# A change to a kernel

A Trainium2 kernel in Tile. Each change is traced through the code before it is run; then its result is given, and at the end why.

## The inputs

From the reference program:

~~~python
kernel_name = 'mk_gnn_preln_d1_gnn_r8_ca77dd'
_drawn_inputs = setup_inputs
def setup_inputs(seed: int=0):
    np.random.seed(seed)
    _w = jnp.asarray
    def _rec_inputs():
        import jax
        import jax.numpy as jnp
        _gk = jax.random.key(seed)
        x = -0.000202 + 1 * jax.random.normal(jax.random.fold_in(_gk, 1), (6250, 128), jnp.float32)
        src = jax.random.randint(jax.random.fold_in(_gk, 2), (200000,), 0, 6250, jnp.int32)
        dst = jnp.minimum((6250 * jax.random.uniform(jax.random.fold_in(_gk, 3), (200000,)) ** 2.0).astype(jnp.int32), 49999)
        _o = jnp.argsort(dst, stable=True)
        src = src[_o]
        dst = dst[_o]
        edge_attr_20 = jax.random.uniform(jax.random.fold_in(_gk, 11), (200000, 20), jnp.float32, 0.0, 1)
        edge_weight1 = jax.random.uniform(jax.random.fold_in(_gk, 13), (200000, 1), jnp.float32, 0.0, 1)
        return (x, src, dst, edge_attr_20, edge_weight1)
    x, src, dst, edge_attr_20, edge_weight1 = _rec_inputs()
    def _L0_gnn_setup():
        import jax, jax.numpy as jnp
        import numpy as np
        N_ATOMS = 6250
        N_PAIRS = 200000
        F = 128
        NF = 128
        RBF = 20
        LOG2 = float(np.log(2.0))
        def shifted_softplus(x):
            return jax.nn.softplus(x) - LOG2
        key = jax.random.key(seed)
        ks = jax.random.split(key, 12)
        inv = lambda n: 1.0 / np.sqrt(n)
        return {'atomic_embedding': jax.random.normal(ks[0], (N_ATOMS, F), jnp.float32), 'pair_indices': jax.random.randint(ks[1], (2, N_PAIRS), 0, N_ATOMS, jnp.int32), 'f_ij': jax.random.uniform(ks[2], (N_PAIRS, RBF), jnp.float32), 'f_ij_cutoff': jax.random.uniform(ks[3], (N_PAIRS, 1), jnp.float32), 'W_in': jax.random.normal(ks[4], (F, NF), jnp.float32) * inv(F), 'W_f1': jax.random.normal(ks[5], (RBF, NF), jnp.float32) * inv(RBF), 'b_f1': jnp.zeros((NF,), jnp.float32), 'W_f2': jax.random.normal(ks[6], (NF, NF), jnp.float32) * inv(NF), 'b_f2': jnp.zeros((NF,), jnp.float32), 'W_o1': jax.random.normal(ks[7], (NF, F), jnp.float32) * inv(NF), 'b_o1': jnp.zeros((F,), jnp.float32), 'W_o2': jax.random.normal(ks[8], (F, F), jnp.float32) * inv(F), 'b_o2': jnp.zeros((F,), jnp.float32)}
    _L0_gnn_all = _L0_gnn_setup()
    _L0_gnn_in = {k: v for k, v in _L0_gnn_all.items() if k in ('W_in', 'W_f1', 'b_f1', 'W_f2', 'b_f2', 'W_o1', 'b_o1', 'W_o2', 'b_o2')}
    del _L0_gnn_all
    return {'x': x, 'src': src, 'dst': dst, 'edge_attr_20': edge_attr_20, 'edge_weight1': edge_weight1, 'L0_gnn_W_in': _L0_gnn_in['W_in'], 'L0_gnn_W_f1': _L0_gnn_in['W_f1'], 'L0_gnn_b_f1': _L0_gnn_in['b_f1'], 'L0_gnn_W_f2': _L0_gnn_in['W_f2'], 'L0_gnn_b_f2': _L0_gnn_in['b_f2'], 'L0_gnn_W_o1': _L0_gnn_in['W_o1'], 'L0_gnn_b_o1': _L0_gnn_in['b_o1'], 'L0_gnn_W_o2': _L0_gnn_in['W_o2'], 'L0_gnn_b_o2': _L0_gnn_in['b_o2']}
def setup_inputs(seed=0):
    import zlib
    import numpy as np
    out = dict(_drawn_inputs(seed))
    spreads = {'L0_gnn_b_f1': (0.0, 0.1),
     'L0_gnn_b_f2': (0.0, 0.1),
     'L0_gnn_b_o1': (0.0, 0.1),
     'L0_gnn_b_o2': (0.0, 0.1)}
    factors = {}
    for name, (base, spread) in spreads.items():
        noise = np.random.default_rng([zlib.crc32(name.encode()), seed]).standard_normal(out[name].shape)
        drawn = base * np.exp(spread * noise) if base else spread * noise
        out[name] = jnp.asarray(drawn.astype(out[name].dtype))
    for name, factor in factors.items():
        out[name] = (out[name] * factor).astype(out[name].dtype)
    return out
~~~

## The kernel

This version passes the check below. Parts that the changes do not touch are left out, as marked.

~~~python
from contextlib import ExitStack
import concourse.bass as bass
import concourse.tile as tile
from concourse import mybir
from concourse._compat import with_exitstack
F32 = mybir.dt.float32
BF16 = mybir.dt.bfloat16
I32 = mybir.dt.int32
I16 = mybir.dt.int16
F16 = mybir.dt.float16
AF = mybir.ActivationFunctionType
ALU = mybir.AluOpType
AX = mybir.AxisListType
PSUM = bass.MemoryType.PSUM
DRAM = bass.MemoryType.DRAM
SP = mybir.EngineType.SP
EPS = 1e-5
P = 128
SC = 1024
SEG = 512
GRP = 16
CAP = 32
OVC = 64
SLOTS = GRP * CAP + OVC
# ... lines 25 to 33 stand in the diff
LCAP = 7
ZK = 120
GK = 126
PREP_GAP = 9
TAIL_AHEAD = 5
WIN = 21
# ... lines 40 to 46 left out
TREL, TC, TLOC, TGRP = 120, 121, 124, 125
ZMAX = 60.0
@with_exitstack
def tile_gnn(ctx: ExitStack, tc: tile.TileContext, x, fB, fG, cT, cG, srcT, srcr, dstr, dstG, win_, wf1, bf1c, wf2, bias,
# ... lines 51 to 53 left out
    NP = x.shape[0]
    NB, RB, BE = fB.shape
    EP = NB * BE
# ... lines 57 to 59 left out
    NSC = EP // SC
    HALF = NSC // 2
    spread = big(NSC)
    NCH = -(-n_edges // P)
    NQ = -(-NCH // 4)
    NPT = NP // P
    groups = node_groups(NP)
    tgroups = [(g * 512, min(4, (NP - g * 512) // P)) for g in range(-(-NP // 512))]
# ... lines 68 to 70 left out
    GN = NP // GRP
# ... lines 72 to 75 left out
    kinds = plan(NQ)
    NI = len(kinds)
    dq, d = {}, 0
# ... lines 79 to 81 left out
    splain = [q for q in range(NI) if kinds[q] == "S"]
    plain = {q: n for n, q in enumerate(splain)}
    mpq = [q for q in range(NI) if kinds[q] == "G"]
# ... lines 85 to 92 stand in the diff
    LB, LE = listed(NS) if spread else (0, 0)
    CE = min(128, EP // P) if spread else EP // P
    CB = min(4 * NS + 64, EP // P) if spread else 0
    lend = splain[LE - 1] if LE else 0
# ... lines 97 to 108 left out
    cp = ctx.enter_context(tc.tile_pool(name="cp", bufs=1))
    dp = ctx.enter_context(tc.tile_pool(name="dp", bufs=1, space=DRAM))
    edge = ctx.enter_context(ExitStack())
    ld = edge.enter_context(tc.tile_pool(name="ld", bufs=3))
    wk = edge.enter_context(tc.tile_pool(name="wk", bufs=2))
    sp_ = edge.enter_context(tc.tile_pool(name="sp", bufs=4))
    ps = edge.enter_context(tc.tile_pool(name="ps", bufs=2, space=PSUM))
    accs = []
    for k in range(NACC):
        a_ = dp.tile([ACC_R + LR, P], F32, name=f"acc{k}")
        accs.append(a_)
    tab = dp.tile([NP * 3, P], BF16, name="tab")
    reld = dp.tile([NSC, SC], BF16, name="reld")
# ... lines 122 to 127 stand in the diff
    fmax = cp.tile([P, NBS + 2 * len(rounds)], F32, name="fmax")
    zcol = cp.tile([P, 4], F32, name="zcol")
    loads = {}
# ... lines 131 to 137 stand in the diff
    bf = wk.tile([P, P], F32, tag="dg", name="bf", bufs=1)
    bo2b = cp.tile([P, P], F32, name="bo2b")
    bo1_sb = cp.tile([P, 1], F32, name="bo1_sb")
    nbo1 = cp.tile([P, 1], F32, name="nbo1")
    srcT_sb = cp.tile([P, EP // P], I16, name="srcT_sb")
# ... lines 143 to 147 left out
    iotw = cp.tile([P, GN // 2 + SLOTS], F16, name="iot")
    iot = iotw[:, GN // 2:]
# ... lines 150 to 167 stand in the diff
    wgt2 = con[:, 2:3]
    trash = con[:, 3:4]
# ... lines 170 to 172 left out
    rowg = con[:, 16:17]
# ... lines 174 to 182 left out
    def rows(t, o, T):
        n = min(T, 2)
        return t[o:o + T * P, :].rearrange("(h p t) f -> p h (t f)", p=P, t=n)
    def wide(t, T):
        return t.rearrange("p (h t) f -> p h (t f)", t=min(T, 2))
    def nodes(t, o, T):
# ... lines 189 to 204 stand in the diff
        nc.vector.tensor_scalar(var[:, :T], mv[:, :T, 1], EPS, None, op0=ALU.add)
        pst[g] = {"mv": mv, "var": var}
    def prep_rs0(g):
        T = groups[g][1]
# ... lines 209 to 212 left out
    def prep_norm(g):
        o, T = groups[g]
        rs = wk.tile([P, 4], F32, tag="rs", name="rs", bufs=1)
        r0 = pst[g]["r0"]
        nc.vector.tensor_tensor(rs[:, :T], r0[:, :T], r0[:, :T], op=ALU.mult)
        nc.vector.tensor_tensor(rs[:, :T], rs[:, :T], pst[g]["var"][:, :T], op=ALU.mult)
        nc.vector.tensor_scalar(rs[:, :T], rs[:, :T], -0.5, 1.5, op0=ALU.mult, op1=ALU.add)
# ... lines 220 to 226 stand in the diff
        T = groups[g][1]
        hps = ps.tile([P, 4, P], F32, tag="B", name="hps", bufs=4)
        for t in range(T):
            nc.tensor.transpose(hps[:, t, :], pst[g]["xn"][:, t, :], idt)
        pst[g]["hps"] = hps
    def prep_relu(g):
        T = groups[g][1]
# ... lines 234 to 237 left out
        T = groups[g][1]
        xps = ps.tile([P, 4, P], F32, tag="B", name="xps", bufs=4)
# ... lines 240 to 243 left out
        T = groups[g][1]
# ... lines 245 to 248 left out
        T = groups[g][1]
# ... lines 250 to 253 left out
        T = groups[g][1]
        nc.scalar.copy(pst[g]["x3"][:, :T, 1], pst[g]["rm"][:, :T])
    def prep_x3(g):
        o, T = groups[g]
# ... lines 258 to 262 left out
        o, T = groups[g]
# ... lines 264 to 267 left out
        t_ = ld.tile([P, FE], F32, tag="fb", name="fb", bufs=2)
# ... lines 269 to 287 left out
    def load_s(k):
        qs = splain[2 * k:2 * k + 2]
# ... lines 290 to 305 left out
    def windows(q):
        s, j = divmod(dq[q], 2)
        _, regs = nc.values_load_multi_w_load_instructions(
            base_i[s % HALF:s % HALF + 1, s // HALF, 2 * j:2 * j + 2], engines=[SP], min_val=0, max_val=caps[s],
# ... lines 310 to 316 stand in the diff
    def s1_pe(q):
        z = ps.tile([P, 512], F32, tag="A", name="z", bufs=4)
        if kinds[q] == "S":
# ... lines 320 to 322 left out
            nc.tensor.matmul(z, wsg[:ZK], mp[q]["tb"][:ZK], start=True, stop=True)
# ... lines 324 to 334 left out
    def s1_oh(q):
# ... lines 336 to 338 left out
        if j == 0:
            rb = loads[k][1]
            oh = wk.tile([P, 512], BF16, tag="oh", name="oh")
# ... lines 342 to 346 left out
    def sb_load(k):
        qs = splain[2 * k:2 * k + 2]
        t_ = ld.tile([P, 2 * SEG], I16, tag="sb", name="sb", bufs=3)
# ... lines 350 to 360 left out
    def s1_eq(q):
# ... lines 362 to 364 left out
        eq = wk.tile([P, 4, P], F32, tag="eq", name="eq", bufs=3)
# ... lines 366 to 372 left out
    def l_eq(k):
        n = 2 * k
        eq = wk.tile([P, 8, P], BF16, tag="eq", name="eql", bufs=3)
# ... lines 376 to 378 left out
    def l_count(g):
        t = ps.tile([P, 512], F32, tag="B", name="lcnt", bufs=4)
        for k in range(2):
            eq = lst.pop(("eq", 2 * g + k))
# ... lines 383 to 401 left out
        t = ps.tile([P, 512], F32, tag="B", name="lpre", bufs=4)
# ... lines 403 to 407 left out
        row = sp_.tile([P, 4 * SW], F32, tag="lrow", name="lrow", bufs=1)
        nc.vector.tensor_scalar(row, j, pre, None, op0=ALU.add)
        oh = sp_.tile([P, P + LCAP + 1], BF16, tag="loh", name="loh", bufs=1)
        nc.vector.tensor_scalar(oh[:, :P + LCAP], iotl, pre, None, op0=ALU.is_equal)
        bad = sp_.tile([P, 4 * SW], F32, tag="lbad", name="lbad", bufs=1)
        nc.vector.tensor_scalar(bad, row, float(P), None, op0=ALU.is_gt)
        nc.vector.scalar_tensor_tensor(bad, j, float(LCAP), bad, op0=ALU.is_gt, op1=ALU.max)
        nc.vector.tensor_scalar(row, row, float(l_base(w) - 1), None, op0=ALU.add)
        nc.vector.scalar_tensor_tensor(j, row, trash, bad, op0=ALU.subtract, op1=ALU.mult)
        nc.vector.tensor_tensor(row, row, j, op=ALU.subtract)
        nc.vector.tensor_tensor(row, row, dup, op=ALU.mult)
# ... lines 419 to 426 left out
        t = wk.tile([P, 4 * SW], BF16, tag="pr", name="lsel", bufs=1)
# ... lines 428 to 435 left out
        t = ps.tile([P, 512], F32, tag="B", name="lid", bufs=4)
        oh, two = lst.pop(("oh", w)), lst.pop(("two", w))
# ... lines 438 to 444 left out
        t_ = wk.tile([P, NACC, P], F32, tag="pt", name="lm")
# ... lines 446 to 452 left out
        dg = wk.tile([P, P], F32, tag="h", name="ldg", bufs=1)
# ... lines 454 to 456 left out
        eq = wk.tile([P, P], F32, tag="dg", name="leq", bufs=1)
        nc.vector.tensor_scalar(eq, mp["L", j].pop("row")[:, :P], idl[:, j:j + 1], None, op0=ALU.is_equal)
        mp["L", j]["eq"] = eq
    def l_sum(j):
        t = ps.tile([P, 512], F32, tag="B", name="lsum", bufs=4)
        for k in range(NACC):
            nc.tensor.matmul(t[:, :P], mp["L", j]["eq"], lst["m", j][:, k], start=(k == 0), stop=(k == NACC - 1))
        nc.tensor.matmul(t[:, P:P + 1], mp["L", j]["eq"], wgt, start=True, stop=True)
# ... lines 465 to 472 left out
        nc.vector.scalar_tensor_tensor(jd[:, 1:2], mp["L", j]["os"][:, P:P + 1], wgt2, jd[:, 0:1], op0=ALU.is_lt,
                                       op1=ALU.mult)
# ... lines 475 to 478 left out
        xg = ps.tile([P, 4, P], F32, tag="A", name="xg", bufs=4)
        W = ps.tile([P, 4, P], F32, tag="A", name="W", bufs=4)
# ... lines 481 to 487 left out
                nc.tensor.matmul(xg[:, c, :], st[q]["oh"][a:a + NR, c * P:(c + 1) * P], wn[a:a + NR, c // 2, :],
                                 start=True, stop=True)
# ... lines 490 to 494 left out
                    nc.tensor.matmul(xg[:, c, :], oh[:GK, c * P:(c + 1) * P], mp[q]["wg"][:GK], start=True, stop=True)
# ... lines 496 to 500 left out
                    nc.tensor.matmul(xg[h:h + OVC, k // 2, :], oh[:GK, k * OVC:(k + 1) * OVC], mp[g]["wg"][:GK],
                                     start=True, stop=True)
# ... lines 503 to 536 left out
            pp = ps.tile([P, 2, 256], F32, tag="B", name="pp", bufs=4)
# ... lines 538 to 540 left out
                    nc.tensor.matmul(pp[:, c, :129], st[q]["eq"][:, k, :], m[:, k, :129], start=True, stop=True)
            st[q]["p"].append(pp)
    def s3_copy(q, h):
        n = min(2, xchunks(q) - 2 * h)
        if h == 0:
            st[q]["s"] = sp_.tile([P, 4, 132], F32, tag="s", name="s")
# ... lines 547 to 582 left out
    def scatter(s, ji, rows=ACC_R):
        k = acc_of(sc_n[0])
        sc_n[0] += 1
        nc.gpsimd.indirect_dma_start(out=accs[k][:rows, :], out_offset=bass.IndirectOffsetOnAxis(ap=ji, axis=0), in_=s,
                                     in_offset=None, compute_op=ALU.add)
# ... lines 588 to 615 stand in the diff
        o = ps_t.rearrange("p (j c) -> p j c", c=4 * w)
# ... lines 617 to 619 left out
    def rank_count(r):
        n = rk[r]["n"]
        t = ps.tile([P, 512], F32, tag="B", name="rkp", bufs=4)
        before_me(t[:, :n * GRP], rk[r]["G"].rearrange("p x g -> p (x g)"), GRP)
# ... lines 624 to 635 stand in the diff
        t = ps.tile([P, 512], F32, tag="B", name="rko", bufs=4)
        before_me(t[:, :rk[r]["n"]], rk[r]["ov"], 1)
        rk[r]["po"] = t
    def rank_slot(r):
# ... lines 640 to 660 stand in the diff
                                    op0=ALU.is_equal)
        mp.setdefault(q, {})["pm"] = pm
# ... lines 663 to 708 stand in the diff
        return 4 * min(4, len(rounds[r]) - 4 * h)
    gf = {}
# ... lines 711 to 717 stand in the diff
        k = NBS + 2 * r + h
        nc.vector.tensor_reduce(fmax[:, k:k + 1], gf[r, h]["f"][:, :hn(r, h)], axis=AX.XY, op=ALU.max,
# ... lines 720 to 722 left out
        t_ = wk.tile([P, 16, P], BF16, tag="ged", name="ged")
# ... lines 724 to 735 left out
    def g_4(r, h):
        n = hn(r, h)
        t_ = gf[r, h]["ged"]
        nc.vector.tensor_tensor(t_[:, :n, 5 * RB:6 * RB], gf[r, h].pop("fr")[:, :n], t_[:, :n, 3 * RB:4 * RB],
# ... lines 740 to 748 stand in the diff
        ed = inputs_of(q)
        for c in range(4):
            nc.tensor.matmul(t, ed[:, c], mp[q]["pm"][:, c, :GRP * CAP], start=(c == 0), stop=(c == 3))
        mp[q]["q"] = t
    def perm_out(q):
        tb = wk.tile([P, 512], BF16, tag="tb", name="tb", bufs=2)
# ... lines 755 to 761 stand in the diff
            ed = inputs_of(p)
            for c in range(4):
                nc.tensor.matmul(t[:, h * OVC:(h + 1) * OVC], ed[:, c], mp[p]["pm"][:, c, GRP * CAP:], start=(c == 0),
# ... lines 765 to 784 stand in the diff
        mp[q]["col"] = t
        if q in xqi:
# ... lines 787 to 795 stand in the diff
        eng = nc.vector.tensor_copy if q in xqi else nc.scalar.copy
        eng(cg.rearrange("p c k -> p (c k)"), mp[q].pop("col")[:, :16])
        mp[q]["cg"] = cg
    def x_eq(q):
        n = xchunks(q)
        cg = mp[q]["cg"]
        eq = wk.tile([P, 4, P], F32, tag="eq", name="eq", bufs=3)
# ... lines 803 to 808 left out
        t = ps.tile([P, 512], F32, tag="B", name="orow", bufs=4)
        nc.tensor.matmul(t[:, :P], onesf, mp[q]["dg"], start=True, stop=True)
# ... lines 811 to 817 left out
    def part_1(q):
        pr = wk.tile([P, 4, 3, P], BF16, tag="mst", name="mst", bufs=PARTS)
        nc.scalar.copy(pr[:, :, 0], high(st[q]["m"]))
        mp[q]["ms"] = pr
    def part_r(q):
        r = wk.tile([P, 4, P], F32, tag="xc", name="pr", bufs=3)
        m = st[q]["m"]
        nc.vector.tensor_tensor(r, m, high(m), op=ALU.subtract)
        st[q]["r"] = r
# ... lines 827 to 838 stand in the diff
    def unit_pe(r, s):
        ts = []
# ... lines 841 to 847 stand in the diff
                    v = slice(g * CAP, (g + 1) * CAP)
                    nc.tensor.matmul(ts[g][:, :GN], mp[q]["ms"][v, s, k], mp[q]["oh"][v],
                                     start=(q == qs[0] and k == 0), stop=(q == qs[-1] and k == 2))
# ... lines 851 to 878 left out
        t_ = ld.tile([P, 4 * CQ], F32, tag="cb", name="cb", bufs=2)
# ... lines 880 to 882 left out
        t_ = wk.tile([P, b - a], I32, tag="mst", name="srci", bufs=PARTS)
# ... lines 884 to 891 left out
    with tc.manual_schedule():
# ... lines 893 to 927 left out
        for gx_ in gxs:
# ... lines 929 to 938 stand in the diff
            nc.vector.tensor_copy(p[:, 0], src)
            nc.vector.tensor_tensor(r, src, p[:, 0], op=ALU.subtract)
# ... lines 941 to 946 left out
        def rel(s, lo, hi, tag, **kw):
# ... lines 948 to 952 left out
            rel_f = wk.tile([HALF, hi - lo], F32, tag="ged" if s == 0 else "eq", name="rel_f", bufs=2 if s == 0 else 3)
# ... lines 954 to 994 left out
        for i in range(2):
            m_ = cp.tile([P, 4, 132], F32, name=f"m{i}")
# ... lines 997 to 1003 stand in the diff
        nc.vector.tensor_copy(seli, tsel.to_broadcast([P, P]))
        nc.vector.tensor_copy(selc[:, 2:3], tsel)
        nc.vector.tensor_copy(selc[:, 1:2], idt[:, TLOC:TLOC + 1])
# ... lines 1007 to 1017 left out
        def at(i, point, fn, *a):
            hooks.setdefault((i, point), []).append((fn, a))
        def run(i, point):
            for fn, a in hooks.pop((i, point), []):
                fn(*a)
# ... lines 1023 to 1080 left out
        mid = clear(NI // 2, busy) - 6 if spread else 0
# ... lines 1082 to 1086 left out
        def late_bias():
# ... lines 1088 to 1090 left out
            bps = ps.tile([P, 4, P], F32, tag="B", name="bps", bufs=4)
# ... lines 1092 to 1102 left out
            t_ = ps.tile([P, 512], F32, tag="B", name="gps", bufs=4)
# ... lines 1104 to 1112 left out
            t_ = ps.tile([P, 512], F32, tag="B", name="lps", bufs=4)
# ... lines 1114 to 1122 left out
        def r0_tp(g):
            T = tgroups[g][1]
            tp = ps.tile([P, 4, P], F32, tag="B", name="rtp", bufs=4)
            for t in range(T):
                nc.tensor.transpose(tp[:, t, :], pst["r", g][:, t, :], idt)
            pst["p", g] = tp
        def r0_add(g):
# ... lines 1130 to 1140 stand in the diff
            at(k, "PE2", bound_sum)
            at(k + 1, "D0", bound_max)
            k = clear(NI - 1, busy)
# ... lines 1144 to 1146 left out
        else:
            for fn in (bound_abs, bound_sum, bound_max):
                at(0, "D0", fn)
            for fn in (large_own, large_any, large_all):
                at(NI + 1, "D0", fn)
# ... lines 1152 to 1160 stand in the diff
            r0_at = i
            at(i - 2, "L", r0_load, g)
            at(i, "PE2", r0_tp, g)
            at(i + 1, "D0", r0_add, g)
# ... lines 1165 to 1185 stand in the diff
                at(t - 6, "D2", g_4, r, h)
                at(t - 5, "A1", g_5, r, h)
        for k in range(1, -(-NS // 2)):
# ... lines 1189 to 1223 left out
        if LE:
            for k in range(NACC):
                for j in range(ZL):
                    at((0, 3, 6, 9)[k] + j + 1, "L", zero_list, k, j)
        for q in mpq:
            at(q - 5, "L", load_g, q)
# ... lines 1230 to 1249 stand in the diff
            at(k, "PE2", s3_pe, q)
            at(k + 1, "A0", s3_copy, q, 0)
            at(k + 1, "A0", s3_copy, q, 1)
            at(k + 1, "DM", s3_idx, q)
# ... lines 1254 to 1272 stand in the diff
                s1_oh(i)
            run(i, "D1")
# ... lines 1275 to 1288 left out
            if 0 <= i - 4 < NI and plainq(i - 4):
                s3_ji(i - 4)
# ... lines 1291 to 1296 stand in the diff
            if 0 <= i - 3 < NI and plainq(i - 3):
                s3_idx(i - 3)
# ... lines 1299 to 1317 left out
    nc.vector.tensor_reduce(dmax, dropT, axis=AX.X, op=ALU.max)
# ... lines 1319 to 1321 left out
    fps = ps.tile([1, 8], F32, tag="A", name="fps", bufs=4)
# ... lines 1323 to 1332 left out
    with tc.For_i(0, redo, 1):
# ... lines 1334 to 1341 left out
        with tc.For_i(0, trips, 1) as ci:
# ... lines 1343 to 1365 left out
            ft = wk.tile([P, P], BF16, tag="oh", name="fft")
# ... lines 1367 to 1390 left out
            z = ps.tile([P, P], F32, tag="A", name="fz", bufs=4)
# ... lines 1392 to 1398 left out
            W = ps.tile([P, P], F32, tag="A", name="fW", bufs=4)
# ... lines 1400 to 1404 left out
            eq = wk.tile([P, P], F32, tag="eq", name="feq", bufs=3)
            nc.vector.tensor_tensor(eq, sb, scol.to_broadcast([P, P]), op=ALU.is_equal)
            pp = ps.tile([P, 132], F32, tag="B", name="fpp", bufs=4)
            nc.tensor.matmul(pp[:, :129], eq, m[:, :129], start=True, stop=True)
            s = wk.tile([P, P], F32, bufs=1, tag="dg", name="fs")
# ... lines 1410 to 1418 left out
    la = ctx.enter_context(tc.tile_pool(name="la", bufs=TAIL_AHEAD + 2))
    tk = ctx.enter_context(tc.tile_pool(name="tk", bufs=3))
    pt = ctx.enter_context(tc.tile_pool(name="pt", bufs=2, space=PSUM))
    with tc.manual_schedule():
        tl = {}
        TG = len(tgroups)
# ... lines 1425 to 1468 left out
        def t_y(g):
# ... lines 1470 to 1472 left out
            tl[g]["y"] = y
        def t_out(g):
# ... lines 1475 to 1481 stand in the diff
                n = min(T, 2)
                for h in range(T // n):
# ... lines 1484 to 1487 left out
                                          y[:full, h * n:(h + 1) * n])
                    if rest:
# ... lines 1490 to 1495 stand in the diff
        for j in range(-1, TG + 4):
            if TAIL_AHEAD <= j + TAIL_AHEAD < TG:
# ... lines 1498 to 1514 left out
def sorted_quads(nq):
    qs, q = [], MP0
    while q < nq - MPEND:
        qs.append(q)
        q += MPGAPS[(len(qs) - 1) % len(MPGAPS)]
# ... lines 1520 to 1534 stand in the diff
def listed(ns):
# ... lines 1536 to 1543 stand in the diff
    return i
def node_groups(n):
# ... lines 1546 to 1548 left out
    return n_sc >= 64
# ... lines 1550 to 1557 stand in the diff
def prep_end(g):
    busy = all_busy(8 * PREP_GAP * (g + 8))
    return clear(prep_start(g) + 2, busy) + 1
def base_caps(n, n_sc):
    groups = node_groups(n)
    kinds = plan(2 * n_sc)
    at, d, s = {}, 0, []
# ... lines 1565 to 1575 left out
    ends = [prep_end(g) for g in range(len(groups))] if big(n_sc) else []
# ... lines 1577 to 1594 left out
    be = 4 * SC
# ... lines 1596 to 1636 left out
    idt = np.eye(P).astype(np.float32)
# ... lines 1638 to 1660 left out
def kernel(**inputs):
# ... lines 1662 to 1667 left out
    for name, a in _layout(inputs).items():
        a = np.ascontiguousarray(a)
        arrays[f"in_{name}_dram"] = a
        args.append(nc.dram_tensor(f"in_{name}_dram", a.shape, mybir.dt.from_np(a.dtype), kind="ExternalInput").ap())
    args.append(nc.dram_tensor("out_0_dram", (n_nodes, P), F32, kind="ExternalOutput").ap())
# ... lines 1673 to 1676 left out
~~~

## The check

Each version is built for the chip and then run in the instruction-level simulator with its race detector on. The run must end, and the outputs must be finite and agree with the reference within bounds. A version can fail by a data race, a semaphore race, a deadlock, NaN or inf, wrong values, a read of memory that it has not written, or a refusal by the build. The simulator fills memory that was never written with NaN and refuses most reads of bytes that still belong to an earlier tile. Tile gives a tile its slot at its first write; tiles of one tag take their slots in the order in which the code first writes them, while other ready work may be reordered; a deadlock over slots is found when the kernel is built.

## Change 1, to the kernel above

~~~diff
--- before.py
+++ after.py
@@ -25,9 +25,11 @@
 MP0 = 8
 MPGAPS = (2, 2, 2, 2, 2, 2, 2, 3)
 MPEND = 1
-RND = 8
-PARTS = 11
-UNITS = (3, 7, 9, 11)
+BAT = 8
+RND = 12
+PARTS = 16
+BULK = 4
+MAGIC = 12582912.0
 SW = 16
 LEARLY = 8
 LLATE = 16
@@ -85,8 +87,10 @@
     mpi = {q: n for n, q in enumerate(mpq)}
     xqs = [q for q in range(NI) if kinds[q] == "X"]
     xqi = {q: n for n, q in enumerate(xqs)}
-    rounds = [mpq[r:r + RND] for r in range(0, len(mpq), RND)]
-    units = unit_its(rounds)
+    rounds = [mpq[r:r + BAT] for r in range(0, len(mpq), BAT)]
+    urounds = [mpq[r:r + RND] for r in range(0, len(mpq), RND)]
+    uslots = unit_slots(rounds, urounds)
+    units = {i for us in uslots for i in us}
     busy = grouped_its(rounds) | units
     NS = len(splain)
     NBS = -(-NS * SEG // BE)
@@ -122,6 +126,7 @@
     src16 = dp.tile([NSC, SC], I16, name="src16")
     fsd = dp.tile([NBS, 3, RB * BE], BF16, name="fsd")
     fone = dp.tile([3, RB, P], BF16, name="fone")
+    rowd = dp.tile([len(kinds), 512], BF16, name="rowd")
     base_d = dp.tile([NSC, SC // WSEG], I32, name="base_d")
     dropd = dp.tile([P, EP // P], BF16, name="dropd")
     con = cp.tile([P, 20], F32, name="con")
@@ -131,7 +136,6 @@
     st = {}
     fst = {}
     idt = cp.tile([P, P], F32, name="idt")
-    x_sb = cp.tile([P, NPT, P], F32, name="x_sb")
     win_sb = cp.tile([P, P], F32, name="win_sb")
     w1f = wk.tile([K1, P], F32, tag="a", name="w1f")
     w2 = cp.tile([P, P], F32, name="w2")
@@ -150,18 +154,15 @@
     tri = cp.tile([P, P], BF16, name="tri")
     onesb = cp.tile([P, P], BF16, name="onesb")
     onesf = cp.tile([P, P], F32, name="onesf")
-    thr = cp.tile([P, GRP - 1], F32, name="thr")
-    ge = cp.tile([P, 4 * RND, GRP + 1], BF16, name="ge")
     dropT = cp.tile([P, EP // P], BF16, name="dropT")
     bf1 = cp.tile([P, 1], F32, name="bf1")
-    selr = cp.tile([P, P], BF16, name="selr")
     seli = cp.tile([P, P], BF16, name="seli")
     selc = cp.tile([P, 4], BF16, name="selc")
     lowb = cp.tile([P, P], BF16, name="lowb")
     mx = cp.tile([P, 4, 132], F32, name="mx")
     gxs = []
     for i in range(2):
-        gx_ = cp.tile([P, 4 * RND, 8], BF16, name=f"gx{i}")
+        gx_ = cp.tile([P, 4 * BAT * BULK, 8], BF16, name=f"gx{i}")
         gxs.append(gx_)
     rowid = con[:, 0:1]
     wgt = con[:, 1:2]
@@ -189,16 +190,18 @@
         return t[:, o:o + T * P].rearrange("f (h p t) -> f h t p", p=P, t=min(T, 2))
     def tiles(t, T):
         return t[:, :T].rearrange("f (h t) p -> f h t p", t=min(T, 2))
+    pst = {}
     def xt_load(g):
         o, T = groups[g]
-        nc.sync.dma_start(wide(x_sb[:, o // P:o // P + T], T), rows(x, o, T))
-    pst = {}
+        t_ = ld.tile([P, 2, P], F32, tag="xt", name="xt", bufs=2)
+        nc.sync.dma_start(wide(t_[:, :T], T), rows(x, o, T))
+        pst["x", g] = t_
     def prep_stat(g):
         o, T = groups[g]
         bn = wk.tile([P, 4, 6], F32, tag="bn", name="bn", bufs=1)
         mv = wk.tile([P, 4, 2], F32, tag="mv", name="mv", bufs=1)
         for t in range(T):
-            nc.vector.bn_stats(bn[:, t], x_sb[:, o // P + t])
+            nc.vector.bn_stats(bn[:, t], pst["x", g][:, t])
         for t in range(T):
             nc.vector.bn_aggr(mv[:, t], bn[:, t])
         var = wk.tile([P, 4], F32, tag="var", name="var", bufs=1)
@@ -220,7 +223,7 @@
         nc.vector.tensor_tensor(rs[:, :T], rs[:, :T], r0[:, :T], op=ALU.mult)
         xn = wk.tile([P, 2, P], F32, tag="rm", name="xn", bufs=1)
         for t in range(T):
-            nc.vector.tensor_scalar(xn[:, t], x_sb[:, o // P + t], pst[g]["mv"][:, t, 0:1], rs[:, t:t + 1],
+            nc.vector.tensor_scalar(xn[:, t], pst["x", g][:, t], pst[g]["mv"][:, t, 0:1], rs[:, t:t + 1],
                                     op0=ALU.subtract, op1=ALU.mult)
         pst[g]["xn"] = xn
     def prep_tp(g):
@@ -310,7 +313,7 @@
             skip_runtime_bounds_check_because="clamped on the chip to [0, top]")
         return regs
     def load_g(q):
-        wg = ld.tile([P, P], BF16, tag="wg", name="wg", bufs=RND + 4)
+        wg = ld.tile([P, P], BF16, tag="wg", name="wg", bufs=BAT + 3)
         for c, r in enumerate(windows(q)):
             nc.sync.dma_start(wg[c * NR:(c + 1) * NR], tab[bass.ds(r * 3, NR), :])
         mp.setdefault(q, {})["wg"] = wg
@@ -588,28 +591,26 @@
     rk = {}
     mp = {}
     def rank_group(r):
-        qs = mpq[RND * r:RND * r + RND]
+        qs = mpq[BAT * r:BAT * r + BAT]
         nc4 = 4 * len(qs)
-        srcf = wk.tile([P, 4 * RND], F32, tag="srcf", name="srcf", bufs=1)
-        o = 4 * (NS + RND * r)
-        nc.vector.tensor_copy(srcf[:, :nc4], srcT_sb[:, o:o + nc4])
+        srcf = wk.tile([P, 4 * BAT], F32, tag="srcf", name="srcf", bufs=1)
+        o = 4 * (NS + BAT * r)
+        nc.vector.tensor_scalar(srcf[:, :nc4], srcT_sb[:, o:o + nc4], float(GN // 2), None, op0=ALU.subtract)
         srcf = srcf[:, :nc4]
-        n = [P, nc4, GRP - 1]
-        nc.vector.tensor_tensor(ge[:, :nc4, 1:GRP], srcf.unsqueeze(2).to_broadcast(n),
-                                thr.unsqueeze(1).to_broadcast(n), op=ALU.is_ge)
-        G = wk.tile([P, 4 * RND, GRP], BF16, tag="G", name="G", bufs=1)
-        nc.vector.tensor_tensor(G[:, :nc4], ge[:, :nc4, :GRP], ge[:, :nc4, 1:], op=ALU.subtract)
-        rk[r] = {"G": G[:, :nc4], "n": nc4, "qs": qs, "srcf": srcf}
+        cnt = wk.tile([P, 4 * BAT], F32, tag="cnt", name="cnt", bufs=1)[:, :nc4]
+        nc.vector.tensor_scalar(cnt, srcf, 1.0 / GN, 0.5 / GN, op0=ALU.mult, op1=ALU.add)
+        nc.vector.tensor_scalar(cnt, cnt, MAGIC, MAGIC, op0=ALU.add, op1=ALU.subtract)
+        n = [P, nc4, GRP]
+        G = wk.tile([P, 4 * BAT, GRP], BF16, tag="G", name="G", bufs=1)
+        nc.vector.tensor_tensor(G[:, :nc4], iot[:, :GRP].unsqueeze(1).to_broadcast(n),
+                                cnt.unsqueeze(2).to_broadcast(n), op=ALU.is_equal)
+        rk[r] = {"G": G[:, :nc4], "n": nc4, "qs": qs, "srcf": srcf, "cnt": cnt}
     def rank_local(r):
-        nc4, srcf = rk[r]["n"], rk[r]["srcf"]
-        cnt = wk.tile([P, 4 * RND], F32, tag="cnt", name="cnt", bufs=1)
-        nc.vector.tensor_reduce(cnt[:, :nc4], ge[:, :nc4, 1:GRP], axis=AX.X, op=ALU.add)
-        loc = wk.tile([P, 4 * RND], F32, tag="loc", name="loc", bufs=1)
-        nc.vector.scalar_tensor_tensor(loc[:, :nc4], cnt[:, :nc4], float(-GN), srcf, op0=ALU.mult, op1=ALU.add)
-        gx = gxs[r % 2]
-        nc.vector.tensor_scalar(gx[:, :nc4, TLOC - ZK], loc[:, :nc4], float(-(GN // 2)), None, op0=ALU.add)
-        nc.vector.tensor_copy(gx[:, :nc4, TGRP - ZK], cnt[:, :nc4])
-        rk[r]["cnt"] = cnt[:, :nc4]
+        nc4 = rk[r]["n"]
+        gx = gx_of(r)
+        nc.vector.scalar_tensor_tensor(gx[:, :, TLOC - ZK], rk[r]["cnt"], float(-GN), rk[r]["srcf"], op0=ALU.mult,
+                                       op1=ALU.add)
+        nc.scalar.copy(gx[:, :, TGRP - ZK], rk[r]["cnt"])
     def before_me(ps_t, src, w):
         n = src.shape[1]
         nc.tensor.matmul(ps_t, tri, src, start=True, stop=False)
@@ -624,12 +625,12 @@
         rk[r]["ps"] = t
     def rank_own(r):
         n = rk[r]["n"]
-        pr = wk.tile([P, 4 * RND, GRP], F32, tag="eq", name="pr", bufs=3)[:, :n]
+        pr = wk.tile([P, 4 * BAT, GRP], F32, tag="eq", name="pr", bufs=3)[:, :n]
         nc.vector.tensor_tensor(pr, rk[r]["ps"][:, :n * GRP].rearrange("p (x g) -> p x g", g=GRP), rk[r]["G"],
                                 op=ALU.mult)
-        rank = wk.tile([P, 4 * RND], F32, tag="rank", name="rank", bufs=1)[:, :n]
+        rank = wk.tile([P, 4 * BAT], F32, tag="rank", name="rank", bufs=1)[:, :n]
         nc.vector.tensor_reduce(rank, pr, axis=AX.X, op=ALU.add)
-        ov = wk.tile([P, 4 * RND], BF16, tag="ov", name="ov", bufs=1)[:, :n]
+        ov = wk.tile([P, 4 * BAT], BF16, tag="ov", name="ov", bufs=1)[:, :n]
         nc.vector.tensor_scalar(ov, rank, float(CAP), None, op0=ALU.is_ge)
         rk[r]["rank"], rk[r]["ov"] = rank, ov
     def rank_over(r):
@@ -640,21 +641,21 @@
         n = rk[r]["n"]
         po = rk[r]["po"][:, :n]
         ov = rk[r]["ov"]
-        a = wk.tile([P, 4 * RND], F32, tag="ra", name="ra", bufs=1)[:, :n]
+        a = wk.tile([P, 4 * BAT], F32, tag="ra", name="ra", bufs=1)[:, :n]
         nc.vector.scalar_tensor_tensor(a, rk[r]["cnt"], float(CAP), rk[r]["rank"], op0=ALU.mult, op1=ALU.add)
-        t = wk.tile([P, 4 * RND], F32, tag="rt", name="rt", bufs=1)
+        t = wk.tile([P, 4 * BAT], F32, tag="rt", name="rt", bufs=1)
         tn = t[:, :n]
         nc.vector.scalar_tensor_tensor(tn, po, float(GRP * CAP), a, op0=ALU.add, op1=ALU.subtract)
         nc.vector.tensor_tensor(tn, tn, ov, op=ALU.mult)
         nc.vector.tensor_tensor(a, a, tn, op=ALU.add)
         nc.vector.scalar_tensor_tensor(tn, po, float(OVC), ov, op0=ALU.is_ge, op1=ALU.mult)
-        pos = wk.tile([P, 4 * RND], F32, tag="pos", name="pos")
+        pos = wk.tile([P, 4 * BAT], F32, tag="pos", name="pos")
         nc.vector.scalar_tensor_tensor(pos[:, :n], tn, 4096.0, a, op0=ALU.mult, op1=ALU.add)
-        o = 4 * (NS + RND * r)
+        o = 4 * (NS + BAT * r)
         nc.vector.tensor_copy(dropT[:, o:o + n], tn)
         rk[r] = {"pos": pos}
     def perm_oh(q):
-        r, j = divmod(mpi[q], RND)
+        r, j = divmod(mpi[q], BAT)
         pm = wk.tile([P, 4, SLOTS], BF16, tag="pm", name="pm")
         for c in range(4):
             nc.vector.tensor_scalar(pm[:, c], iot[:, :SLOTS], rk[r]["pos"][:, 4 * j + c:4 * j + c + 1], None,
@@ -663,46 +664,50 @@
     def high(t):
         return t.bitcast(BF16)[:, :, 1::2]
     gi = {}
-    def g_index(r):
-        n = len(rounds[r])
-        d = dq[rounds[r][0]]
-        dg = ld.tile([P, 4 * RND], I32, tag="gd", name="gd", bufs=2)
-        nc.sync.dma_start(dg[:, :4 * n], dstG[:, 4 * RND * r:4 * RND * r + 4 * n])
-        cg = ld.tile([P, 4 * RND], F32, tag="gc", name="gc", bufs=2)
-        nc.sync.dma_start(cg[:, :4 * n], cG[:, 4 * RND * r:4 * RND * r + 4 * n])
-        bx = ld.tile([P, 4 * RND], I32, tag="gb", name="gb", bufs=2)
-        m = 4 * n - 2
-        nc.sync.dma_start(bx[:, :m], base_d.rearrange("s k -> (s k)")[2 * d:2 * d + m].unsqueeze(0)
-                          .to_broadcast([P, m]))
-        gi[r] = dg, cg, bx
-    def g_rel(r):
-        n = len(rounds[r])
-        dg, _, bx = gi[r]
-        rl = wk.tile([P, 4 * RND], F32, tag="ra", name="grel", bufs=1)[:, :4 * n]
-        fa = wk.tile([P, 4 * RND], F32, tag="rt", name="gfar", bufs=1)[:, :4 * n]
-        four = lambda t: t.rearrange("p (j w c) -> p j w c", w=2, c=2)
+    def gx_of(r):
+        o = 4 * BAT * (r % BULK)
+        return gxs[r // BULK % 2][:, o:o + 4 * len(rounds[r])]
+    def g_index(b):
+        rs = range(b * BULK, min((b + 1) * BULK, len(rounds)))
+        n = sum(len(rounds[r]) for r in rs)
+        o = 4 * BAT * BULK * b
+        dg = ld.tile([P, 4 * BAT * BULK], I32, tag="gd", name="gd", bufs=1)
+        nc.sync.dma_start(dg[:, :4 * n], dstG[:, o:o + 4 * n])
+        cg = ld.tile([P, 4 * BAT * BULK], F32, tag="gc", name="gc", bufs=1)
+        nc.sync.dma_start(cg[:, :4 * n], cG[:, o:o + 4 * n])
+        bx = ld.tile([P, 4 * BAT * BULK], I32, tag="gb", name="gb", bufs=1)
+        for r in rs:
+            d = dq[rounds[r][0]]
+            m = 4 * len(rounds[r]) - 2
+            k = 4 * BAT * (r % BULK)
+            nc.sync.dma_start(bx[:, k:k + m], base_d.rearrange("s k -> (s k)")[2 * d:2 * d + m].unsqueeze(0)
+                              .to_broadcast([P, m]))
+        gi[b] = dg, cg, bx, n
+    def four(t, n):
+        return t[:, :4 * n].rearrange("p (j w c) -> p j w c", w=2, c=2)
+    def g_rel(b):
+        dg, _, bx, n = gi[b]
+        rl = wk.tile([P, 4 * BAT * BULK], F32, tag="grel", name="grel", bufs=1)
+        fa = wk.tile([P, 4 * BAT * BULK], F32, tag="gfar", name="gfar", bufs=1)
         for w in range(2):
-            b = bx.rearrange("p (j x) -> p j x", x=4)[:, :n, w]
-            nc.vector.tensor_tensor(four(rl)[:, :, w], four(dg[:, :4 * n])[:, :, w],
-                                    b.unsqueeze(2).to_broadcast([P, n, 2]), op=ALU.subtract)
-        nc.vector.tensor_scalar(fa, rl, 0.0, None, op0=ALU.is_lt)
-        nc.vector.scalar_tensor_tensor(fa, rl, float(WIN), fa, op0=ALU.is_ge, op1=ALU.add)
-        nc.vector.scalar_tensor_tensor(rl, fa, 16384.0, rl, op0=ALU.mult, op1=ALU.add)
-        gx = four_gx(r)
+            v = bx.rearrange("p (j x) -> p j x", x=4)[:, :n, w]
+            nc.vector.tensor_tensor(four(rl, n)[:, :, w], four(dg, n)[:, :, w], v.unsqueeze(2).to_broadcast([P, n, 2]),
+                                    op=ALU.subtract)
+        rn, fn = rl[:, :4 * n], fa[:, :4 * n]
+        nc.vector.tensor_scalar(fn, rn, 0.0, None, op0=ALU.is_lt)
+        nc.vector.scalar_tensor_tensor(fn, rn, float(WIN), fn, op0=ALU.is_ge, op1=ALU.add)
+        nc.vector.scalar_tensor_tensor(rn, fn, 16384.0, rn, op0=ALU.mult, op1=ALU.add)
+        gx = gxs[b % 2][:, :4 * n, 0].rearrange("p (j w c) -> p j w c", w=2, c=2)
         for w in range(2):
-            nc.vector.tensor_scalar(gx[:, :, w], four(rl)[:, :, w], float(1 + WIN * w), None, op0=ALU.add)
-    def four_gx(r):
-        n = len(rounds[r])
-        return gxs[r % 2][:, :4 * n, 0].rearrange("p (j w c) -> p j w c", w=2, c=2)
-    def g_cut(r):
-        n = 4 * len(rounds[r])
-        _, cg, _ = gi.pop(r)
-        gx = gxs[r % 2]
+            nc.vector.tensor_scalar(gx[:, :, w], four(rl, n)[:, :, w], float(1 + WIN * w), None, op0=ALU.add)
+    def g_cut(b):
+        _, cg, _, n = gi.pop(b)
+        gx, cg = gxs[b % 2][:, :4 * n], cg[:, :4 * n]
         k = TC - ZK
-        nc.vector.tensor_copy(gx[:, :n, k], cg[:, :n])
-        nc.vector.tensor_tensor(cg[:, :n], cg[:, :n], gx[:, :n, k], op=ALU.subtract)
-        nc.vector.tensor_copy(gx[:, :n, k + 1], cg[:, :n])
-        nc.vector.tensor_tensor(gx[:, :n, k + 2], cg[:, :n], gx[:, :n, k + 1], op=ALU.subtract)
+        nc.vector.tensor_copy(gx[:, :, k], cg)
+        nc.vector.tensor_tensor(cg, cg, gx[:, :, k], op=ALU.subtract)
+        nc.vector.tensor_copy(gx[:, :, k + 1], cg)
+        nc.vector.tensor_tensor(gx[:, :, k + 2], cg, gx[:, :, k + 1], op=ALU.subtract)
     def halves(r):
         return [h for h in range(2) if len(rounds[r]) > 4 * h]
     def hn(r, h):
@@ -711,7 +716,7 @@
     def g_load(r, h):
         n = hn(r, h)
         t_ = ld.tile([P, 16, RB], F32, tag="fe", name="fe", bufs=2)
-        o = 4 * RND * r + 16 * h
+        o = 4 * BAT * r + 16 * h
         nc.sync.dma_start(t_[:, :n], fG[:, o * RB:(o + n) * RB].rearrange("p (k r) -> p k r", r=RB))
         gf[r, h] = {"f": t_}
     def g_max(r, h):
@@ -740,9 +745,9 @@
                                 op=ALU.subtract)
     def g_5(r, h):
         n = hn(r, h)
-        nc.scalar.copy(gf[r, h]["ged"][:, :n, ZK:], gxs[r % 2][:, 16 * h:16 * h + n])
+        nc.scalar.copy(gf[r, h]["ged"][:, :n, ZK:], gx_of(r)[:, 16 * h:16 * h + n])
     def inputs_of(q):
-        r, j = divmod(mpi[q], RND)
+        r, j = divmod(mpi[q], BAT)
         return gf[r, j // 4]["ged"][:, 4 * (j % 4):4 * (j % 4) + 4]
     def permute(q):
         t = ps.tile([P, 512], F32, tag="B", name="pq", bufs=4)
@@ -755,7 +760,7 @@
         nc.scalar.copy(tb, mp[q].pop("q"))
         mp[q]["tb"] = tb
     def over_pe(q):
-        r, j = divmod(mpi[q], RND)
+        r, j = divmod(mpi[q], BAT)
         qs = rounds[r][j // 2 * 2:j + 1]
         t = ps.tile([P, 512], F32, tag="B", name="po", bufs=4)
         for h, p in enumerate(qs):
@@ -765,20 +770,17 @@
                                  stop=(c == 3))
         mp[q]["po"] = t
     def over_out(q):
-        r, j = divmod(mpi[q], RND)
+        r, j = divmod(mpi[q], BAT)
         w = (j % 2 + 1) * OVC
         if j < 2:
             tx_ = wk.tile([P, 512], BF16, tag="tx", name="tx")
             mp[xqs[r]] = {"tb": tx_}
-            if len(rounds[r]) < RND:
+            if len(rounds[r]) < BAT:
                 nc.vector.memset(tx_, 0.0)
         o = j // 2 * 2 * OVC
         nc.scalar.copy(mp[xqs[r]]["tb"][:, o:o + w], mp[q].pop("po")[:, :w])
     def places_pe(q):
         tb = mp[q]["tb"]
-        t = ps.tile([P, 512], F32, tag="B", name="rel", bufs=4)
-        nc.tensor.matmul(t[:GK], selr[:, :GK], tb, start=True, stop=True)
-        mp[q]["rel"] = t
         t = ps.tile([P, 512], F32, tag="B", name="col", bufs=4)
         for c in range(4):
             nc.tensor.matmul(t[:, 4 * c:4 * c + 4], tb[:, c * P:(c + 1) * P], selc, start=True, stop=True)
@@ -787,9 +789,14 @@
             t = ps.tile([P, 512], F32, tag="B", name="ids", bufs=4)
             nc.tensor.matmul(t, seli, tb, start=True, stop=True)
             mp[q]["ids"] = t
+    def places_row(q):
+        nc.sync.dma_start(rowd[q:q + 1, :], mp[q]["tb"][TREL:TREL + 1, :])
+        t_ = ld.tile([P, 512], BF16, tag="rg", name="rg", bufs=2)
+        nc.sync.dma_start(t_[:GK], rowd[q:q + 1, :].to_broadcast([GK, 512]))
+        mp[q]["row"] = t_
     def places_oh(q):
         oh = wk.tile([P, 512], BF16, tag="ohg", name="ohg")
-        nc.vector.tensor_scalar(oh[:GK], mp[q].pop("rel")[:GK], rowg[:GK], None, op0=ALU.is_equal)
+        nc.vector.tensor_scalar(oh[:GK], mp[q].pop("row")[:GK], rowg[:GK], None, op0=ALU.is_equal)
         mp[q]["ohg"] = oh
     def places_out(q):
         cg = sp_.tile([P, 4, 4], F32, tag="cg", name="cg", bufs=PARTS + 5)
@@ -827,12 +834,12 @@
     def part_2(q):
         nc.scalar.copy(mp[q]["ms"][:, :, 1], high(st[q]["r"]))
     def part_3(q):
-        r = st.pop(q)["r"]
+        r = st[q]["r"]
         nc.vector.tensor_tensor(mp[q]["ms"][:, :, 2], r, high(r), op=ALU.subtract)
     def unit_oh(r, s, h):
-        qs = rounds[r]
+        qs = urounds[r]
         for q in qs[:len(qs) // 2] if h == 0 else qs[len(qs) // 2:]:
-            so = wk.tile([P, GN], BF16, tag="so", name="so", bufs=RND + 2)
+            so = wk.tile([P, GN], BF16, tag="so", name="so", bufs=RND + 1)
             nc.vector.tensor_scalar(so, iotw[:, :GN], mp[q]["cg"][:, s, 1:2], None, op0=ALU.is_equal)
             mp[q]["oh"] = so
     un = {}
@@ -841,7 +848,7 @@
         for g in range(4):
             t = ps.tile([P, 512], F32, tag="B", name="un", bufs=4)
             ts.append(t)
-        qs = rounds[r]
+        qs = urounds[r]
         for q in qs:
             for k in range(3):
                 for g in range(4):
@@ -929,10 +936,7 @@
             nc.vector.memset(gx_, 0.0)
         nc.vector.memset(dropT, 0.0)
         nc.vector.tensor_copy(wgtb, wgt)
-        nc.vector.memset(ge[:, :, 0:1], 1.0)
-        nc.vector.memset(ge[:, :, GRP:], 0.0)
         nc.vector.tensor_scalar(tri, iot[:, :P], lane, None, op0=ALU.is_gt)
-        nc.vector.tensor_scalar(thr, iot[:, 1:GRP], float(GN), None, op0=ALU.mult)
         def split3(dst, src, rows, c0, tag):
             p = wk.tile([rows, 3, P], BF16, tag="e", name=f"{tag}_parts")
             r = wk.tile([rows, P], F32, tag="xc", name=f"{tag}_rem", bufs=3)
@@ -997,7 +1001,6 @@
             nc.vector.tensor_copy(m_[:, :, 128:129], wgt.unsqueeze(1).to_broadcast([P, 4, 1]))
             ms.append(m_)
         nc.vector.tensor_copy(mx[:, :, 128:129], wgt.unsqueeze(1).to_broadcast([P, 4, 1]))
-        nc.vector.tensor_copy(selr, idt[:, TREL:TREL + 1].to_broadcast([P, P]))
         tsel = sp_.tile([P, 1], F32, tag="ltot", name="tsel", bufs=1)
         nc.vector.scalar_tensor_tensor(tsel, idt[:, TGRP:TGRP + 1], float(GN), idt[:, TLOC:TLOC + 1], op0=ALU.mult,
                                        op1=ALU.add)
@@ -1130,11 +1133,6 @@
             o, T = tgroups[g]
             v = nodes(accT, o, T)
             nc.vector.tensor_tensor(v, tiles(pst["p", g], T), v, op=ALU.add)
-        def x_bias(t):
-            n = min(4, NPT - t)
-            v = x_sb[:, t:t + n]
-            nc.vector.tensor_tensor(v, v, bo2b.unsqueeze(1).to_broadcast([P, n, P]),
-                                    op=ALU.add)
         if spread:
             k = clear(mid + 9, busy)
             at(k - 1, "D2", bound_abs)
@@ -1152,9 +1150,6 @@
         at(mid, "L", late_loads)
         at(mid + 6 if spread else 0, "PE2", late_bias)
         at(mid + 7 if spread else 0, "D0", late_add)
-        for t in range(0, NPT, 4):
-            i = mid + 8 * (t // 4) if spread else 0
-            at(min(i + 9, NI + 1), "D2", x_bias, t)
         r0_at = 0
         for g in range(len(tgroups)):
             i = clear(max(r0_at + 1, ret_at + 5), busy)
@@ -1165,21 +1160,20 @@
         for r, qs in enumerate(rounds):
             p = qs[0]
             early = p < 11
-            at(max(0, p - 18), "L", g_index, r)
-            at(0 if early else p - 11, "D2", rank_group, r)
-            at(0 if early else p - 10, "D2", rank_local, r)
-            at(1 if early else clear(p - 9, units), "PE2", rank_count, r)
-            at(2 if early else clear(p - 9, units) + 1, "D0", rank_own, r)
-            k = 2 if early else clear(p - 7, units)
-            at(k, "PE2", rank_over, r)
-            at(k + 1, "D0", rank_slot, r)
-            assert k + 1 <= p - 5
-            at(1 if early else p - 12, "D2", g_rel, r)
-            at(1 if early else p - 12, "D2", g_cut, r)
+            at(0 if early else p - 12, "D2", rank_group, r)
+            at(0 if early else p - 12, "D2", rank_local, r)
+            at(1 if early else p - 11, "PE2", rank_count, r)
+            at(2 if early else p - 10, "D0", rank_own, r)
+            at(2 if early else p - 7, "PE2", rank_over, r)
+            at(3 if early else p - 6, "D0", rank_slot, r)
+            if r % BULK == 0:
+                at(max(0, p - 20), "L", g_index, r // BULK)
+                at(1 if early else p - 16, "D2", g_rel, r // BULK)
+                at(1 if early else p - 14, "D2", g_cut, r // BULK)
             for h in halves(r):
                 t = p + 8 * h
                 at(max(0, t - 16), "L", g_load, r, h)
-                at(0 if t < 9 else t - 9, "D2", g_max, r, h)
+                at(0 if t < 9 else t - 8, "D2", g_max, r, h)
                 at(0 if t < 9 else t - 9, "A1", g_1, r, h)
                 at(1 if t < 9 else t - 8, "D2", g_2, r, h)
                 at(2 if t < 9 else t - 7, "A1", g_3, r, h)
@@ -1230,20 +1224,22 @@
             at(q - 5, "D2", perm_oh, q)
             at(q - 4, "PE2", permute, q)
             at(q - 3, "A0", perm_out, q)
-            r, j = divmod(mpi[q], RND)
+            r, j = divmod(mpi[q], BAT)
             if j % 2 or q == mpq[-1]:
                 at(q - 4, "PE2", over_pe, q)
                 at(q - 3, "A0", over_out, q)
             at(q - 2, "PE1", places_pe, q)
-            at(q - 1, "D0", places_oh, q)
+            at(q - 2, "L", places_row, q)
             at(q - 1, "A0", places_out, q)
+            at(q, "D0", places_oh, q)
             at(q + 1, "DR", part_r, q)
-            at(q + 1, "A2", part_1, q)
+            at(q + 2, "A0", part_1, q)
             at(q + 2, "DR", part_3, q)
-            at(q + 2, "A0", part_2, q)
+            at(q + 2, "A1b", part_2, q)
         for q in xqs:
             at(q - 2, "PE1", places_pe, q)
-            at(q - 1, "D0", places_oh, q)
+            at(q - 2, "L", places_row, q)
+            at(q, "D0", places_oh, q)
             at(q - 1, "D0", places_out, q)
             at(q, "D0", x_eq, q)
             k = clear(q + 3, busy)
@@ -1254,19 +1250,19 @@
             at(k + 2, "A0", s3_ji, q)
             at(k + 2, "S", s3_scatter, q)
         last = mpq[-1]
-        for r in range(len(rounds)):
-            for s, k in enumerate(unit_slots(rounds, r)):
-                at(k - 1, "D2", unit_oh, r, s, 0)
+        for r, us in enumerate(uslots):
+            for s, k in enumerate(us):
+                at(k - 2, "D2", unit_oh, r, s, 0)
                 at(k - 1, "D2", unit_oh, r, s, 1)
                 at(k, "PE2", unit_pe, r, s)
                 at(k + 1, "D1", unit_evac, r, s)
         banked = {prep_tp: 1, prep_mm: 1, rank_count: 1, rank_over: 1, permute: 1, over_pe: 1, over_row: 1,
-                  late_bias: 1, r0_tp: 1, l_count: 1, l_sum: 1, l_before: 1, l_place: 1, unit_pe: 4, places_pe: 2,
+                  late_bias: 1, r0_tp: 1, l_count: 1, l_sum: 1, l_before: 1, l_place: 1, unit_pe: 4, places_pe: 1,
                   s3_pe: 2}
         full = {-1: False}
         r0_end = r0_at
         s1_pe(0)
-        for i in range(max(NI + 12, last + 16, r0_end + 2, lend + 30)):
+        for i in range(max(NI + 12, last + 18, r0_end + 2, lend + 30)):
             run(i, "L")
             run(i, "D0")
             if i < NI:
@@ -1291,6 +1287,7 @@
             run(i, "A1")
             if 0 <= i - 1 < NI:
                 s2_copy(i - 1)
+            run(i, "A1b")
             run(i, "DM")
             if 0 <= i - 1 < NI:
                 s2_m(i - 1)
@@ -1475,7 +1472,7 @@
             o, T = tgroups[g]
             w = T * P
             y = tk.tile([P, 4, P], F32, tag="yo", name="yo")
-            nc.vector.tensor_tensor(y[:, :T], tl[g]["y"][:, :T], x_sb[:, o // P:o // P + T, :], op=ALU.add)
+            nc.vector.tensor_tensor(y[:, :T], tl[g]["y"][:, :T], tl["x", g][:, :T], op=ALU.add)
             if N - o >= w:
                 nc.sync.dma_start(rows(out, o, T), wide(y[:, :T], T))
             else:
@@ -1490,6 +1487,12 @@
                         nc.sync.dma_start(out[b + full * n:b + full * n + rest, :].rearrange("(p t) f -> p t f", p=1),
                                           y[full:full + 1, h * n:h * n + rest])
             del tl[g]
+        for g in range(TG):
+            o, T = tgroups[g]
+            x_ = la.tile([P, 4, P], F32, tag="x", name="tx_in", bufs=TG)
+            nc.scalar.dma_start(wide(x_[:, :T], T), rows(x, o, T))
+            nc.gpsimd.tensor_tensor(x_[:, :T], x_[:, :T], bo2b.unsqueeze(1).to_broadcast([P, T, P]), op=ALU.add)
+            tl["x", g] = x_
         for g in range(min(TAIL_AHEAD, TG)):
             for k in (1, 2, 3):
                 t_load(g, k)
@@ -1520,15 +1523,26 @@
     return qs
 def plan(nq):
     gs = sorted_quads(nq)
-    ends = {q + 1 for q in gs[RND - 1::RND]} | ({gs[-1] + 1} if gs else set())
+    ends = {q + 1 for q in gs[BAT - 1::BAT]} | ({gs[-1] + 1} if gs else set())
     out = []
     for q in range(nq):
         out.append("G" if q in gs else "S")
         if q in ends:
             out.append("X")
     return out
-def unit_slots(rounds, r):
-    return [rounds[r][-1] + k for k in UNITS]
+def unit_slots(rounds, urounds):
+    taken = {qs[0] + k for qs in rounds for k in (-11, -7)}
+    out = []
+    for qs in urounds:
+        i, us = qs[-1] + 3, []
+        for k in range(4):
+            while i in taken:
+                i += 2
+            us.append(i)
+            taken.add(i)
+            i += (4, 2, 4, 0)[k] if qs is not urounds[-1] else 2
+        out.append(us)
+    return out
 def grouped_its(rounds):
     its = {q + k for qs in rounds for q in qs for k in (-4, -2)}
     return its | {qs[-1] for qs in rounds}
@@ -1536,8 +1550,6 @@
     k = (ns - LEARLY - LLATE) // SW
     b = (ns - LLATE - SW * k) // 4 * 4
     return b, b + SW * k
-def unit_its(rounds):
-    return {i for r in range(len(rounds)) for i in unit_slots(rounds, r)}
 def clear(i, busy, n=1):
     while any(i + k in busy for k in range(n)):
         i += 1
@@ -1550,8 +1562,9 @@
 def all_busy(nq):
     kinds = plan(nq)
     gs = [q for q, k in enumerate(kinds) if k == "G"]
-    rounds = [gs[r:r + RND] for r in range(0, len(gs), RND)]
-    return grouped_its(rounds) | unit_its(rounds)
+    rounds = [gs[r:r + BAT] for r in range(0, len(gs), BAT)]
+    urounds = [gs[r:r + RND] for r in range(0, len(gs), RND)]
+    return grouped_its(rounds) | {i for us in unit_slots(rounds, urounds) for i in us}
 def prep_start(g):
     busy = all_busy(8 * PREP_GAP * (g + 8))
     return clear(7 + PREP_GAP * (g - 1), busy) - 1
~~~

### Trace

**Step 1. The hunks.**
- Constants: `BAT = 8` for batches, `RND = 12` for unit rounds, `PARTS = 16`, `BULK = 4`, `MAGIC`.
- `urounds`, `uslots` and `units` replace fixed `UNITS`.
- `rowd` is a new DRAM tile. `x_sb`, `ge`, `thr` and `selr` go. `gx0/1` grow to 128 columns of 8.
- `xt_load`, `prep_stat` and `prep_norm` use tag `xt`, two bufs. `wg` goes from 12 to 11.
- `rank_group` and `rank_local` use a rounding division; `cnt` is written earlier.
- `g_index`, `g_rel` and `g_cut` work on four batches; `gd`, `gc`, `gb`, `grel`, `gfar` have one buf each.
- `places_pe` loses the `rel` bank; `places_row` adds two DMAs and tag `rg`.
- `part_1`, `part_2` and `unit_oh` move; `so` goes from 10 to 13.
- `x_bias` goes; the tail reloads `x` and adds `bo2b` on GpSimd.
- Schedules, `plan`, `unit_slots` and `all_busy` follow.

**Step 2. Indices of the grouped quads.** There are 200000/128 = 1563 chunks, so NQ = 391. `sorted_quads` gives 8,10,…,22,25,…; with the X inserted after index 23, batch b starts at 8+18b, steps by 2, and X is at 24+18b. There are 180 G quads: 22 full batches, one of 4, and 15 rounds of exactly 12. The last G is 410, its X is 412, and NI is 414.

**Step 3. Unit slots.** `taken` begins with -3, 1, 15, 19, 33, 37, 51, 55, 69, 73. Round 0 ends at 32: slots 35, 39, 41, 45. Round 1 ends at 58: 61, 65, 67, 71. The pattern repeats by 54. The last round gives 413, 415, 417, 419; its evacuation at 420 is below the loop bound of at least 428. Slots are odd while `grouped_its` is even, so four `un` banks do not meet those.

**Step 4. Does `mst` run out at 16?** Round 0 holds 12 until unit 45. `part_1` at `q + 2` first writes for 34, 36, 38, 40 at 36, 38, 40, 42, filling 16. The next, for 44, is at 46, after the unit at 45. In round 1 the fifth later tile is q=70 at 72, after 71. It fits exactly, with no write waiting on a later matmul.

**Step 5. `cg` at `PARTS + 5` = 21.** For q=8 the last reader is `unit_oh` at 44. Tiles written by then: G 8 through 44, 17 of them, and X 24 and 42, making 19. Round 1 also gives 19.

**Step 6. `wg` at 11.** The first tile of batch 0 is also read for X=24. The twelfth tile is q=32, loaded at `q - 5` = 27. `s2_copy(i - 1)` handles X at 25, so its gather precedes 27.

**Step 7. `so` at 13.** Two units two apart, 39 and 41, put `unit_oh(…, 0)` for 41 at 39 "D2", the iteration of the earlier `unit_pe`. If "PE2" runs before "D2", all 12 are already being released. If not, VectorE waits for a matmul whose one-hots were written at 37 and 38. Could that close a cycle? It needs a PE instruction ahead of that matmul to wait on later VectorE work. The lines that place "PE2" and "D2" are left out; no printed line makes such a cycle.

**Step 8. The rounding.** `srcf` is src-196 with GN = 392 if NP = 6272. Then `cnt` rounds (src-195.5)/392, which is floor((src+0.5)/392). The nearest tie is 0.5/392 away, far above fp32 error, and adding 1.5·2^23 rounds to an integer; the Trainium skill gives VectorE as fp32 inside. For src=0 it gives 0; for 6249 it gives 15. The location src-392g-196 stays in -196..195, exact in BF16. `iot[:, :GRP]` starts at 0, as the old `thr` from `iot[:, 1:GRP]` shows.

**Step 9. Bulk indices.** `bx` gets 4n-2 columns per batch, and its reads touch 4j and 4j+1, at most 4n-3; unwritten columns are not read. `gx` halves alternate per four batches, so a buffer is rewritten after a whole block in between. Block 0 runs `rank_local` at 0, `g_rel` and `g_cut` at 1, before `g_5` at 3. Its read of later `base_d` rows at 0 needs them made in the preamble; those lines are left out.

**Step 10. `places_row`.** `perm_out` at q-3 writes `tb`; the DMA at q-2 "L" reads row `TREL`, and the readback depends on that DRAM write, which Tile tracks. `places_oh` at q "D0" reads `rg`. Writes come every two iterations, so two bufs hold q and q+2. X=24 has its `tx` from `over_out` at 19. The values are the same BF16 row that `selr` used to broadcast.

**Step 11. Parts.** `part_r` at q+1 makes `r`. `part_1` at q+2 "A0" reads `m`; the next grouped quad's `m`, for q+2, is written only at q+3. `part_2` and `part_3` at q+2 read `r`; the next `pr` tile comes at q+3, in a three-deep tag. `part_3` no longer pops `st[q]`.

**Step 12. `xt` and the tail.** Two bufs suffice if loads run at most two groups ahead; the calls are left out. The `pst["x", g]` key does not collide with `pst[g]`. In the tail, 13 tiles of 2048 B have 13 bufs, and GpSimd adds two SBUF operands, legal there; `t_out` reads that tile.

**Step 13. Space.** Removed: 25088 for `x_sb`, about 1400 for constants, 256 for `wg`, 128 for `loc`. Added: 15360 `mst`, 3072 `gx`, 2352 `so`, 2048 `xt`, 2048 `rg`, 768 indices, 1024 `grel`/`gfar`, 320 `cg`. The net is about 100 bytes of growth; the full total cannot be formed.

**Step 14. Forecast.** No printed line yields a fault. The riskiest new access is the reuse of `mst`, closed by `at(q + 2, "A0", part_1, q)` coming one iteration after the last unit slot. What remains open is the unseen call of `xt_load` and the "D2"/"PE2" order, either of which would show as a deadlock. A pass is expected.

Verdict before the run: it passes the check (chance of passing: 73 in 100).

### Result

The version passed the check. It also gave the right result on a Trainium2 chip.

## Why change 1 passed

A near version deadlocked:

~~~text
DeadlockException: Deadlock detected!
Tile mst_4348 (needed by I-4349, InstTensorCopy from kernel.py::827) is waiting for a slot of tag 'mst' (without tag= or offset=, a tile's tag is its name) of pool 'wk' (bufs=16); all of that tag's slots are held by mst_1195, mst_1372, mst_1516, mst_1688, mst_1878, mst_2027, mst_2195, mst_2320, mst_2620, mst_2797, mst_2900, mst_3054, mst_3183, mst_3355, mst_3615, mst_3760.
Tile xg_4398 (needed by I-4401, InstMatmult from kernel.py::498) is waiting for a slot of tag 'A' of pool 'ps' (bufs=4); all of that tag's slots are held by W_4333, W_4399, xg_4332, z_4343.
[cut]
~~~

From that version to this one:

~~~diff
--- before.py
+++ after.py
@@ -596,8 +596,8 @@
         srcf = wk.tile([P, 4 * BAT], F32, tag="srcf", name="srcf", bufs=1)
         o = 4 * (NS + BAT * r)
-        nc.vector.tensor_copy(srcf[:, :nc4], srcT_sb[:, o:o + nc4])
+        nc.vector.tensor_scalar(srcf[:, :nc4], srcT_sb[:, o:o + nc4], float(GN // 2), None, op0=ALU.subtract)
         srcf = srcf[:, :nc4]
         cnt = wk.tile([P, 4 * BAT], F32, tag="cnt", name="cnt", bufs=1)[:, :nc4]
-        nc.vector.tensor_scalar(cnt, srcf, 1.0 / GN, 0.5 / GN - 0.5, op0=ALU.mult, op1=ALU.add)
+        nc.vector.tensor_scalar(cnt, srcf, 1.0 / GN, 0.5 / GN, op0=ALU.mult, op1=ALU.add)
         nc.vector.tensor_scalar(cnt, cnt, MAGIC, MAGIC, op0=ALU.add, op1=ALU.subtract)
         n = [P, nc4, GRP]
@@ -1163,6 +1163,6 @@
             at(0 if early else p - 12, "D2", rank_group, r)
             at(0 if early else p - 12, "D2", rank_local, r)
-            at(1 if early else p - 9, "PE2", rank_count, r)
-            at(2 if early else p - 8, "D0", rank_own, r)
+            at(1 if early else p - 11, "PE2", rank_count, r)
+            at(2 if early else p - 10, "D0", rank_own, r)
             at(2 if early else p - 7, "PE2", rank_over, r)
             at(3 if early else p - 6, "D0", rank_slot, r)
@@ -1532,5 +1532,5 @@
     return out
 def unit_slots(rounds, urounds):
-    taken = {qs[0] + k for qs in rounds for k in (-9, -7)}
+    taken = {qs[0] + k for qs in rounds for k in (-11, -7)}
     out = []
     for qs in urounds:
~~~

The easiest place to break is the `mst` tag: `PARTS = 16` holds one round of 12 plus four tiles of the next. `at(q + 2, "A0", part_1, q)` allocates each tile, and `unit_pe`, reading `mp[q]["ms"]`, releases them at the round's last slot.

In this version `taken` uses `(-11, -7)`, giving 15, 19, 33, 37, 51, 55. Round 0 ends at quad 32, so its units fall at 35, 39, 41, 45. The seventeenth tile, for q=44, is written at 46, one iteration after the release.

The near version uses `(-9, -7)`, giving 17, 19, 35, 37, 53, 55. Slots 35 and 37 are both refused, so the units fall at 39, 43, 45, 49. The tile for q=44 at 46 then waits for a matmul three iterations later. The message says this: `mst_4348`, needed by an `InstTensorCopy`, finds all 16 slots held. ScalarE stops there, and `xg_4398`, waiting on tag `A`, likely shows PE blocked behind it.

Moving `rank_count` to `p - 11` is what lets `taken` free 35 while `rank_count` keeps its iteration clear of a four-bank unit. The rule, that under `tc.manual_schedule()` a slot's release must not need work behind its waiter, fits the message; the counts come from the code.

The trace in hindsight. The forecast was right. Step 4 decided it, with step 3: sixteen `mst` tiles, the next write at 46, the unit at 45; for round 1, 72 after 71. The near run shows how thin that margin is. One detail is false, in step 5: q=8 is in the first half of its round, which `at(k - 2, "D2", unit_oh, r, s, 0)` reads at 43, not 44; the count of 19 stays the same. Steps 7, 9 and 12 rested on left-out lines: the "D2"/"PE2" order, the preamble's `base_d`, and the calls of `xt_load`. The pass settles for this version that none of the three deadlocks or misreads, and that the total space, which step 13 could not form, fits.

To carry over. When a change of schedule moves the reader that releases a tag's slots, recompute that reader's iteration from the slot-avoidance set and compare it with the write that needs the next slot, for more than one round.
